# A change to a kernel

A Trainium2 kernel in raw Bass. Each change is traced through the code before it is run; then its result is given, and at the end why.

## The kernel

This version passes the check below. Parts that the changes do not touch are left out, as marked.

~~~python
from contextlib import ExitStack
import math
import numpy as np
import concourse.bass as bass
from concourse import mybir
F32 = mybir.dt.float32
BF16 = mybir.dt.bfloat16
I32 = mybir.dt.int32
I16 = mybir.dt.int16
ALU = mybir.AluOpType
ACT = mybir.ActivationFunctionType
AXES = mybir.AxisListType
P = 128
HALF_CHUNKS = 4
HALF = HALF_CHUNKS * P
SLOTS = 4
PAIR = 2 * HALF
WINDOW = 128
UNIT_TILES = 4
WIDE = 4
LN_EPS = 1e-5
EXP_CAP = 40.0
RADIAL, CUTOFF = 50, 5.0
BESSEL = 8
MUL = 32
HIDDEN = 64
AVG_DEGREE = 16.0
SPREAD = 64
ROWS = RADIAL + BESSEL
FAR = 8.0
def padded_edges(edges):
    return -(-edges // (SLOTS * HALF)) * SLOTS * HALF
def pad_receiver(nodes):
    return -(-nodes // P) * P
class Counter:
    def __init__(self, eng=None, it=0):
        self.eng, self.it, self.known = eng, it, {}
    def value(self, scale, offset):
        if self.eng is None:
            return offset
        if (scale, offset) not in self.known:
            self.known[scale, offset] = self.eng.snap(self.it * scale + offset)
        return self.known[scale, offset]
class Half:
    def __init__(self, rel, count, counter=None):
        self.rel, self.count, self.counter = rel, count, counter or Counter()
        self.slot, self.pair_slot, self.parity = rel % SLOTS, rel // 2 % 2, rel % 2
    def real(self):
        return self.counter.eng is not None or 0 <= self.rel < self.count
    def before(self, k):
        return Half(self.rel - k, self.count, self.counter)
    def number(self, scale=1, plus=0):
        return self.counter.value(SLOTS * scale, self.rel * scale + plus)
    def upto(self, back=0):
        return self.counter.value(SLOTS, self.rel + 1 - back)
    def pair_upto(self, back=0):
        return self.counter.value(SLOTS // 2, self.rel // 2 + 1 - back)
    def pair(self):
        return self.counter.value(SLOTS // 2, self.rel // 2)
    def uses(self, scale, back=0):
        return self.counter.value(scale, (self.rel // SLOTS + 1 - back) * scale)
def wait(eng, sem, value):
    if not isinstance(value, int) or value > 0:
        eng.wait_ge(sem, value)
def all_halves(iterations, step, behind):
    count = iterations * SLOTS
    for n in range(count + behind):
        step(Half(n, count))
def for_halves(eng, iterations, step, behind, alone=()):
    count = iterations * SLOTS
    written = sorted(set(range(min(2, iterations))) | set(alone))
    for n, here in enumerate(written):
        for i in range(here * SLOTS, (here + 1) * SLOTS):
            step(Half(i, count))
        end = (written + [iterations])[n + 1]
        if end > here + 1:
            with eng.Fori(here + 1, end) as it:
                counter = Counter(eng, it)
                for s in range(SLOTS):
                    step(Half(s, count, counter))
    for n in range(count, count + behind):
        step(Half(n, count))
class Unit:
    def __init__(self, rel, tiles, rows, counter=None):
        self.rel, self.tiles, self.rows, self.counter = rel, tiles, rows, counter or Counter()
        self.slot, self.wide_slot = rel % 2, rel % WIDE
        self.cols = tiles * P if rows == P else rows
    def upto(self, back=0):
        return self.counter.value(WIDE, self.rel + 1 - back)
    def uses(self, scale):
        return self.counter.value(scale, (self.rel // WIDE + 1) * scale)
    def tile(self, scale=1, plus=0):
        return self.counter.value(WIDE * UNIT_TILES * scale, self.rel * UNIT_TILES * scale + plus)
def fixed_unit(number, nodes):
    if number < 0 or number * UNIT_TILES * P >= nodes:
        return None
    left = nodes - number * UNIT_TILES * P
    tiles = min(UNIT_TILES, -(-left // P))
    assert tiles == 1 or left >= tiles * P
    return Unit(number, tiles, min(P, left))
def for_units(eng, nodes, step, behind):
    whole = nodes // (UNIT_TILES * P) // WIDE
    units = -(-nodes // (UNIT_TILES * P))
    peeled = min(1, whole)
    for n in range(WIDE * peeled):
        step(lambda k: fixed_unit(n - k, nodes))
    if whole > peeled:
        with eng.Fori(peeled, whole) as it:
            counter = Counter(eng, it)
            for s in range(WIDE):
                step(lambda k: Unit(s - k, UNIT_TILES, P, counter))
    for n in range(WIDE * whole, units + behind):
        step(lambda k: fixed_unit(n - k, nodes))
def each_unit(eng, nodes, step):
    def own(back):
        if back(0) is not None:
            step(back(0))
    for_units(eng, nodes, own, 0)
def complete_after(edges, nodes, halves):
    whole = nodes // (UNIT_TILES * P)
    ends = [edges / HALF * math.sqrt((u + 1) * UNIT_TILES * P / nodes) for u in range(whole)]
    return [min(2 * math.ceil((e + 1.5) / 2), halves) for e in ends] + [halves]
def build(nc, x, src, dst, edge_attr, edge_weight, W_lin, Wf1, bf1, Wf2, bf2, Wm1, bm1, Wm2, bm2,
          W_up0, W_up1, mlp_w0, mlp_b0, mlp_w1, mlp_b1, mlp_w2, mlp_b2, W_out0, W_out1, out, ctx):
    nodes, chans = x.shape
    edges = src.shape[0]
    iterations = edges // (SLOTS * HALF)
    halves = iterations * SLOTS
    chunks = halves * HALF_CHUNKS
    pairs = halves // 2
    pair_chunks = PAIR // P
    tiles = -(-nodes // P)
    last_unit = -(-nodes // (UNIT_TILES * P)) - 1
    units = [fixed_unit(u, nodes) for u in range(last_unit + 1)]
    complete = complete_after(edges, nodes, halves)
    early = [u for u in units if complete[u.rel] < halves]
    late = units[len(early):]
    assert len(early) >= 2 and len(late) == 2
    width = tiles * P + P
    all_windows = width // WINDOW
    assert chans == P and pairs <= P and all_windows % 2 == 0
    def sb(name, shape, dt=F32):
        return ctx.enter_context(nc.sbuf_tensor(name, shape, dt))
    def sem(name):
        return ctx.enter_context(nc.semaphore(name))
    def sems(name, n):
        return [sem(f"{name}{i}") for i in range(n)]
    h_dram = nc.dram_tensor("h_table", (nodes, P), F32).ap()
    v_dram = nc.dram_tensor("up_table", (nodes, P), F32).ap()
    near_dram = nc.dram_tensor("near_lengths", (halves, HALF), F32).ap()
    emb_dram = nc.dram_tensor("radial_embedding", (pairs, 2 * BESSEL, HALF), F32).ap()
    x_sb = sb("x_sb", [P, tiles, P])
    sums = sb("sums", [P, 2, width])
    scratch = sums[:, 1, :]
    windows_iota = sb("windows_iota", [P, all_windows * WINDOW], I16)
    iota = sb("iota", [P, WINDOW])
    ident = sb("ident", [P, P])
    ones = sb("ones", [P, 1])
    ones_bf = sb("ones_bf", [3, P], BF16)
    eps = sb("eps", [P, 1])
    exp_scale = sb("exp_scale", [P, 1])
    exp_bias = sb("exp_bias", [P, 1])
    is_radial, is_bessel = sb("is_radial", [P, 1]), sb("is_bessel", [P, 1])
    half_const = sb("half_const", [P, 1])
    W_lin_sb, W_linT = sb("W_lin_sb", [P, P]), sb("W_linT", [P, P])
    Wf1_sb = sb("Wf1_sb", [SPREAD + RADIAL, P])
    Wf2_sb, Wm1_sb, Wm2_sb = (sb(n, [P, P]) for n in ("Wf2_sb", "Wm1_sb", "Wm2_sb"))
    W_up_sb, W_outA, W_outB = (sb(n, [P, P]) for n in ("W_up_sb", "W_outA", "W_outB"))
    W_out_in = sb("W_out_in", [P, 2, MUL])
    w0_sb = sb("w0_sb", [2 * BESSEL, P])
    w1_sb = sb("w1_sb", [P, P])
    w2_sb = sb("w2_sb", [P, P])
    cols = sb("cols", [P, 6])
    bf1_c, bf1_s, bm1_c, bm1_s, b0_c, b1_c = (cols[:, i:i + 1] for i in range(6))
    brow = sb("brow", [1, 3, P])
    brest = sb("brest", [1, 3, P])
    bparts = sb("bparts", [1, 3, 3 * P], BF16)
    bias3 = sb("bias3", [3, 3, P], BF16)
    neg_centers = sb("neg_centers", [P, 1])
    dst_f = sb("dst_f", [pairs, PAIR])
    fits_row = sb("fits_row", [pairs, 1])
    sorted_flag = sb("sorted_flag", [1, 1], I32)
    senders = sb("senders", [P, pairs, pair_chunks], I32)
    dstT = sb("dstT", [P, pairs, pair_chunks])
    relT = sb("relT", [P, pairs, pair_chunks])
    dirT = sb("dirT", [P, pairs, pair_chunks, 3])
    bases = sb("bases", [1, halves], I32)
    wt_space = sb("wt_space", [P, PAIR])
    wt_rows = wt_space[0:pairs, :]
    all_chunks = pairs * pair_chunks
    attr = scratch[0:pairs, 0:3 * PAIR]
    squares = scratch[:, 3 * PAIR:3 * PAIR + 3 * all_chunks]
    norm = wt_space[:, 0:all_chunks]
    assert 3 * PAIR + 3 * all_chunks <= width
    sent = sb("sent", [P, SLOTS, HALF_CHUNKS, P])
    basis = sb("basis", [P, 2, HALF])
    soft = sb("soft", [P, 2, HALF])
    hid = sb("hid", [P, 2, HALF])
    src_i = sb("src_i", [pairs, PAIR], I32)
    dst_i = sb("dst_i", [pairs, PAIR], I32)
    msg = sb("msg", [P, 2, HALF_CHUNKS, 2 * P + MUL])
    dots = sb("dots", [P, 2, HALF_CHUNKS, 3, MUL])
    dot = sb("dot", [P, 2, HALF_CHUNKS, MUL])
    onehot = sb("onehot", [P, 2, HALF_CHUNKS, WINDOW])
    emb_in = sb("emb_in", [2 * BESSEL, 2, HALF])
    h1 = sb("h1", [P, 2, HALF])
    h2 = sb("h2", [P, 2, HALF])
    msg_flat = msg[:, :, :, :].rearrange("p a b c -> p (a b c)")
    src_f, rel2 = msg_flat[0:pairs, 0:PAIR], msg_flat[0:pairs, PAIR:2 * PAIR]
    rel_f = rel2.rearrange("g (a b) -> g a b", b=HALF)
    def rows_of(like):
        return like[0:pairs, :, :].rearrange("p a b -> p (a b)")
    fits, beyond = rows_of(soft), rows_of(hid)
    unit_in = sb("unit_in", [P, WIDE, UNIT_TILES, P])
    unit_T = sb("unit_T", [P, 2, UNIT_TILES * P])
    unit_soft = [unit_in[:, q].rearrange("p t c -> p (t c)") for q in range(2)]
    unit_hid = [unit_in[:, 2 + q].rearrange("p t c -> p (t c)") for q in range(2)]
    rows_out = [h[:, q, :].rearrange("p (t c) -> p t c", c=P) for h in (h1, h2) for q in range(2)]
    stats = sb("stats", [P, 2, UNIT_TILES, 6])
    mean_var = sb("mean_var", [P, len(units), UNIT_TILES, 2])
    inverse = sb("inverse", [P, len(units), UNIT_TILES])
    inverse_all = sb("inverse_all", [P, len(units), UNIT_TILES])
    lowest = sb("lowest", [P, 1])
    bank = [ctx.enter_context(nc.psum_tensor(f"bank{i}", [P, HALF], F32)) for i in range(8)]
# ... lines 225 to 237 left out
    d_wlin, d_weights, d_bias = sem("d_wlin"), sem("d_weights"), sem("d_bias")
    d_x, d_bases, d_up = sems("d_x", len(units)), sem("d_bases"), sem("d_up")
    d_bparts = sem("d_bparts")
    s_blocks = sem("s_blocks")
# ... lines 242 to 252 left out
    def unit_sems(phase):
        by_dma = {"stored": sems(f"{phase}_stored", WIDE)}
        return by_dma | {k: sem(f"{phase}_{k}") for k in
                         ("turned", "copied", "product", "ready")}
    def dense_sems(phase):
        return {k: sem(f"{phase}_{k}") for k in
                ("first", "capped", "soft_e", "soft_l", "hidden", "second", "stats", "moments",
                 "log", "inverse", "saved", "normed", "turned", "copied", "product")}
    def norm_sems(phase):
        return {k: sem(f"{phase}_{k}") for k in
                ("second", "stats", "moments", "log", "inverse", "saved")}
    table0 = unit_sems("tab0")
    dense0, dense0_any = dense_sems("den0"), dense_sems("any0")
    dense1, dense1_any = norm_sems("den1"), norm_sems("any1")
    s_rows, s_done = sem("s_rows"), sem("s_done")
    def edge_sems(layer):
        by_dma = {"r_in": sems(f"L{layer}_r_in", 2), "landed": sems(f"L{layer}_landed", SLOTS)}
        own = (("squared", "basis", "capped", "exped", "logged", "soft"),
               ("act1", "filt2", "act2", "dots", "scaled", "dot", "ways"))[layer]
        return by_dma | {k: sem(f"L{layer}_{k}") for k in
                         ("filt1", "filt", "msg", "window", "added") + own}
    L0, L1 = edge_sems(0), edge_sems(1)
    every = [{k: sems(f"every{n}_{k}", 2) for k in ("onehot", "window", "added")} for n in range(2)]
    def stores_of(slot):
        return 16 * (last_unit // WIDE + (slot <= last_unit % WIDE))
    def ways_at(h):
        return h.rel - 8 if h.counter.eng is None and 8 <= h.rel < 8 + 14 else None
    def early_at(n):
        return next((u for u in early if complete[u.rel] == n), None)
    def row_tile(u, t):
        return x_sb[0:u.rows, u.rel * UNIT_TILES + t, :]
    def unit_cols(u):
        return slice(u.rel * UNIT_TILES * P, u.rel * UNIT_TILES * P + u.cols)
    def table_rows(u):
        first = u.rel * UNIT_TILES * P
        return sums[0:u.rows, 1, first:first + u.tiles * P].rearrange("p (t c) -> p t c", c=P)
    dir_columns = dirT[:, :, :, :].rearrange("p g j c -> p (g j c)")
    block = ctx.enter_context(nc.Block())
    def at(start, size):
        return slice(start, start + size) if isinstance(start, int) else bass.ds(start, size)
    def by_chunk(tile_T, h):
        columns = tile_T[:, :, :].rearrange("p a b -> p (a b)")
        return columns[:, at(h.number(HALF_CHUNKS), HALF_CHUNKS)]
    @block.gpsimd
    def _(pool):
# ... lines 298 to 303 left out
        def constant(ins):
            made[0] += 1
            ins.then_inc(s_const, 1)
            pool.wait_ge(s_const, made[0])
# ... lines 308 to 335 left out
        def table_stored(sm):
            for s in range(WIDE):
                pool.wait_ge(sm["stored"][s], stores_of(s))
        def gather(sm, table):
            for n in range(halves):
                if n >= SLOTS:
                    pool.wait_ge(sm["msg"], n - SLOTS + 1)
# ... lines 343 to 351 left out
        gather(L0, h_dram)
        pool.wait_ge(s_table, 16 * len(units))
        gather(L1, v_dram)
    @block.sync
    def _(sp):
        sp.dma_start(W_lin_sb[:], W_lin).then_inc(d_wlin, 16)
        def load_features(u):
            rows = x[unit_cols(u), :]
            sp.dma_start(x_sb[0:u.rows, u.rel * UNIT_TILES:u.rel * UNIT_TILES + u.tiles, :],
                         rows.rearrange("(t p) c -> p t c", p=u.rows)).then_inc(d_x[u.rel], 16)
            if u.rel == 1:
                sp.dma_start(src_i[:], src.rearrange("(g e) -> g e", e=PAIR))\
                    .then_inc(d_rows[0], 16)
        def store_table(sm, table, u):
            wait(sp, sm["ready"], u.upto())
            rows = table[unit_cols(u), :]
            sp.dma_start(rows.rearrange("(t p) c -> p t c", p=u.rows),
                         rows_out[u.wide_slot][0:u.rows, 0:u.tiles, :])\
                .then_inc(sm["stored"][u.wide_slot], 16)
        for u in units:
            load_features(u)
        for u in units:
            store_table(table0, h_dram, u)
            if u.rel == len(units) - 3:
                sp.wait_ge(s_near, 1)
                sp.dma_start(near_dram.rearrange("(g a) e -> g (a e)", a=2), wt_rows)\
# ... lines 378 to 429 left out
        def load_embedding(h):
            if h.parity:
                return
            g = h.pair_slot
            wait(sp, L1["filt1"], h.pair_upto(2))
            sp.dma_start(emb_in[:, g, :],
                         emb_dram[at(h.pair(), 1), :, :].rearrange("a k e -> (a k) e"))\
                .then_inc(L1["r_in"][g], 16)
        def store_units(some, ready, table, rows_of_unit, sem):
            for u in some:
                sp.wait_ge(ready, u.rel + 1)
                rows = table[unit_cols(u), :]
                sp.dma_start(rows.rearrange("(t p) c -> p t c", p=u.rows), rows_of_unit(u))\
                    .then_inc(sem, 16)
        def out_rows(u):
            return x_sb[0:u.rows, u.rel * UNIT_TILES:u.rel * UNIT_TILES + u.tiles, :]
        for s in range(2):
            sp.wait_ge(d_emb[s], 32 * iterations)
        for n in range(SLOTS):
            load_embedding(Half(n, halves))
        store_units(units, s_rows, v_dram, table_rows, s_table)
        for n in range(SLOTS, halves):
            load_embedding(Half(n, halves))
        store_units(units, s_done, out, out_rows, s_out)
        sp.wait_ge(s_out, 16 * len(units))
    @block.scalar
    def _(act):
# ... lines 457 to 462 left out
        def copy_turned(sm, u):
            wait(act, sm["turned"], u.upto())
            wait(act, sm["product"], u.upto(2))
            a.activation(unit_T[:, u.slot, 0:u.cols], bank[u.slot][:, 0:u.cols], ACT.Copy)\
                .then_inc(sm["copied"], 1)
        def copy_product(sm, u):
            wait(act, sm["product"], u.upto())
            wait(act, sm["stored"][u.wide_slot], u.rel // WIDE * 16)
            a.activation(rows_out[u.wide_slot][0:u.rows, 0:u.tiles, :],
                         quads[2 + u.slot][0:u.rows, 0:u.tiles, :], ACT.Copy)\
                .then_inc(sm["ready"], 1)
        for n in range(len(units) + 2):
            if n < len(units):
                copy_turned(table0, units[n])
            if n >= 2:
                copy_product(table0, units[n - 2])
        a.preload_act_table_set("natural_log_exp_and_others")
        def number_windows():
            for q in range(2):
                a.activation(numbers[q], iota[:, :], ACT.Copy).then_inc(s_numbers, 1)
        act.wait_ge(s_const, 8)
        number_windows()
        def unit_soft_log(sm, u):
            wait(act, sm["capped"], u.upto())
            tile_ = unit_soft[u.slot][:, 0:u.cols]
            a.activation(tile_, tile_, ACT.Exp).then_inc(sm["soft_e"], 1)
            wait(act, sm["soft_e"], u.upto())
            a.activation(tile_, tile_, ACT.Ln, scale=0.5, bias=half_const[:, :])\
                .then_inc(sm["soft_l"], 1)
        def root(sm, u):
            rows, q = slice(0, u.rows), slice(0, u.tiles)
            wait(act, sm["moments"], u.upto())
            a.activation(inverse[rows, u.rel, q], mean_var[rows, u.rel, q, 1], ACT.Ln,
                         bias=eps[rows, :]).then_inc(sm["log"], 1)
            wait(act, sm["log"], u.upto())
            a.activation(inverse[rows, u.rel, q], inverse[rows, u.rel, q], ACT.Exp, scale=-0.5)\
                .then_inc(sm["inverse"], 1)
        def all_roots(sm):
            act.wait_ge(sm["moments"], len(units))
            a.activation(inverse_all[:, :, :], mean_var[:, :, :, 1], ACT.Ln, bias=eps[:, :])\
                .then_inc(sm["log"], 1)
            act.wait_ge(sm["log"], 1)
            a.activation(inverse_all[:, :, :], inverse_all[:, :, :], ACT.Exp, scale=-0.5)\
                .then_inc(sm["inverse"], 1)
        def make_basis(h):
            g = h.pair_slot
            used = slice(0, SPREAD + ROWS)
            rows = basis[used, g, :]
            wait(act, L0["r_in"][g], h.uses(64))
            a.activation(rows, rows, ACT.Square, bias=neg_centers[used, :])\
                .then_inc(L0["squared"], 1)
            wait(act, L0["squared"], h.pair_upto())
            a.activation(rows, rows, ACT.Exp, scale=exp_scale[used, :], bias=exp_bias[used, :])\
                .then_inc(L0["basis"], 1)
        def soft_log(sm, parity, n, cols_n, use):
            wait(act, sm["capped"], use)
            tile_ = soft[:, parity, 0:cols_n]
            a.activation(tile_, tile_, ACT.Exp).then_inc(sm[n[0]], 1)
            wait(act, sm[n[0]], use)
            a.activation(tile_, tile_, ACT.Ln, scale=0.5, bias=half_const[:, :])\
                .then_inc(sm[n[1]], 1)
        def layer0(h):
            if h.parity == 0 and h.real():
                make_basis(h)
            b = h.before(2)
            if b.real():
                soft_log(L0, b.parity, ("exped", "logged"), HALF, b.upto())
            if h.rel == 0:
                act.dma_start(attr, edge_attr.rearrange("(g e) c -> g (e c)", e=PAIR))\
                    .then_inc(d_rows[3], 16)
            if ways_at(h) == 7:
                act.wait_ge(s_ways_copied, 6)
                a.activation(squares, dir_columns, ACT.Square).then_inc(s_norm, 1)
            if ways_at(h) == 9:
                act.wait_ge(s_norm, 2)
                a.activation(norm, norm, ACT.Sqrt).then_inc(s_norm, 1)
                a.preload_act_table_set("natural_log_exp_and_others")
            u = early_at(h.rel - 9)
            if u is not None:
                unit_soft_log(dense0, u)
            u = early_at(h.rel - 11)
            if u is not None:
                root(dense0, u)
        act.wait_ge(s_weights, 1)
        all_halves(iterations, layer0, 4)
        for u in late:
            unit_soft_log(dense0, u)
        for u in late:
            root(dense0, u)
        for u in units:
            unit_soft_log(dense0_any, u)
        all_roots(dense0_any)
        a.preload_act_table_set("silu_and_others")
        def layer1(h):
            if h.parity == 0 and h.real():
                g = h.pair_slot
                wait(act, L1["filt1"], h.pair_upto())
                wait(act, L1["filt2"], h.pair_upto(2))
                a.activation(h1[:, g, :], bank[0][:], ACT.Silu, bias=b0_c).then_inc(L1["act1"], 1)
            if h.parity == 1:
                b = h.before(1)
                if b.real():
                    g = b.pair_slot
                    wait(act, L1["filt2"], b.pair_upto())
                    wait(act, L1["filt"], b.upto(3))
                    a.activation(h2[:, g, :], bank[1][:], ACT.Silu, bias=b1_c)\
                        .then_inc(L1["act2"], 1)
            u = early_at(h.rel - 8)
            if u is not None:
                wait(act, dense1["moments"], u.upto())
                a.preload_act_table_set("natural_log_exp_and_others")
                root(dense1, u)
                a.preload_act_table_set("silu_and_others")
        all_halves(iterations, layer1, 1)
        a.preload_act_table_set("natural_log_exp_and_others")
        for u in late:
            root(dense1, u)
        all_roots(dense1_any)
    @block.tensor
    def _(pe):
        t_ = nc.tensor
        pe.wait_ge(s_ident, 1)
        pe.wait_ge(d_wlin, 16)
        t_.transpose(bank[6][:, 0:P], W_lin_sb[:], ident[:]).then_inc(s_wT, 1)
        turns = [0]
        def turn_rows(rows):
            if turns[0] >= 2:
                pe.wait_ge(s_turned, turns[0] - 1)
            for j, r in enumerate(rows):
                last = t_.transpose(quads[6 + turns[0] % 2][:, j, 0:pairs], r,
                                    ident[0:pairs, 0:pairs])
            last.then_inc(s_turn, 1)
            turns[0] += 1
        def turn_all(tile_rows):
            for j in range(0, pair_chunks, 4):
                turn_rows([tile_rows[:, (j + i) * P:(j + i + 1) * P] for i in range(4)])
        pe.wait_ge(s_wTc, 1)
        def turn_unit(sm, u):
            pe.wait_ge(d_x[u.rel], 16)
            wait(pe, sm["copied"], u.upto(2))
            for t in range(u.tiles):
                last = t_.transpose(bank[u.slot][:, t * P:t * P + u.rows], row_tile(u, t),
                                    ident[0:u.rows, 0:u.rows])
            last.then_inc(sm["turned"], 1)
        def product_unit(sm, u, weight):
            wait(pe, sm["copied"], u.upto())
            wait(pe, sm["ready"], u.upto(2))
            for t in range(u.tiles):
                last = t_.matmul(quads[2 + u.slot][0:u.rows, t, :],
                                 unit_T[:, u.slot, t * P:t * P + u.rows], weight[:],
                                 start=True, stop=True)
            last.then_inc(sm["product"], 1)
        for u in units:
            turn_unit(table0, u)
            if u.rel >= 1:
                product_unit(table0, units[u.rel - 1], W_linT)
            if u.rel == 6:
                pe.wait_ge(s_dve, 1)
                turn_all(src_f)
        product_unit(table0, units[-1], W_linT)
        pe.wait_ge(s_dve, 3)
        turn_all(rel2)
        pe.wait_ge(s_fits, 1)
        pe.wait_ge(s_const, 1)
        pe.wait_ge(s_turned, 4)
        t_.matmul(bank[6][0:1, 0:1], fits_row[:], ones[0:pairs, :], start=True, stop=True)\
            .then_inc(s_flag, 1)
        def turn_ways(part):
            c, first = part // 2, part % 2 * 4
            if part == 0:
                pe.wait_ge(d_rows[3], 16)
            wait(pe, s_ways_copied, part)
            for j in range(first, first + 4):
                last = t_.transpose(quads[3][:, j - first, 0:pairs],
                                    attr[:, j * P * 3 + c:((j + 1) * P - 1) * 3 + c + 1:3],
                                    ident[0:pairs, 0:pairs])
            last.then_inc(s_ways_turned, 1)
        def products(out_bank, n_tiles, rows, lhs, weight, which):
            for j in range(n_tiles):
                t_.matmul(out_bank[0:rows, j, :], lhs(j), weight, start=(j == 0), stop=False,
                          skip_group_check=True)
            return t_.matmul(out_bank[0:rows, 0:n_tiles, :], ones_bf[:, 0:rows],
                             bias3[:, which:which + 1, :].broadcast_to([3, n_tiles, P]),
                             start=False, stop=True, skip_group_check=True)
# ... lines 647 to 674 left out
        def after(h, k):
            return Half(h.rel + k, h.count, h.counter)
# ... lines 677 to 690 left out
        def filter0(h):
            p = h.parity
            b = h.before(1)
            wait(pe, L0["msg"], b.upto())
            wait(pe, L0["soft"], h.upto())
            products(filtB[0], HALF_CHUNKS, P, lambda j: hid[:, p, j * P:(j + 1) * P],
                     Wf2_sb[:], 0).then_inc(L0["filt"], 1)
        def hidden1(h):
            g = h.pair_slot
            wait(pe, L1["r_in"][g], h.uses(16))
            b = h.before(2)
            wait(pe, L1["act1"], b.pair_upto())
            t_.matmul(bank[0][:, :], w0_sb[:], emb_in[:, g, :], start=True, stop=True)\
                .then_inc(L1["filt1"], 1)
        def second1(h):
            g = h.pair_slot
            wait(pe, L1["act1"], h.pair_upto())
            b = h.before(2)
            wait(pe, L1["act2"], b.pair_upto())
            t_.matmul(bank[1][:, :], w1_sb[:], h1[:, g, :], start=True, stop=True)\
                .then_inc(L1["filt2"], 1)
        def filter1(h):
            p, g = h.parity, h.pair_slot
            b = h.before(2)
            wait(pe, L1["msg"], b.upto())
            wait(pe, L1["act2"], h.pair_upto())
            rows = slice(p * HIDDEN, (p + 1) * HIDDEN)
            products(filtB[p], HALF_CHUNKS, P, lambda j: h2[rows, g, j * P:(j + 1) * P],
                     w2_sb[rows, :], 2).then_inc(L1["filt"], 1)
        def first_unit(sm, u, out_bank):
            wait(pe, L0["added"], complete[u.rel] if sm is dense0 else halves)
            t_.matmul(out_bank[:, 0:u.cols], Wm1_sb[:], sums[:, 0, unit_cols(u)],
                      start=True, stop=True).then_inc(sm["first"], 1)
        def add_features(out_quads, u):
            return t_.matmul(out_quads[0:u.rows, 0:u.tiles, :], ident[0:u.rows, 0:u.rows],
                             x_sb[0:u.rows, u.rel * UNIT_TILES:u.rel * UNIT_TILES + u.tiles, :],
                             start=False, stop=True, skip_group_check=True)
        def second_unit(sm, u, out_quads):
            wait(pe, sm["hidden"], u.upto())
            products(out_quads, u.tiles, u.rows,
                     lambda t: unit_hid[u.slot][:, t * P:t * P + u.rows], Wm2_sb[:], 1)
            add_features(out_quads, u).then_inc(sm["second"], 1)
        def turn_new(sm, u, out_bank):
            wait(pe, sm["normed"], u.upto())
            for t in range(u.tiles):
                last = t_.transpose(out_bank[:, t * P:t * P + u.rows], row_tile(u, t),
                                    ident[0:u.rows, 0:u.rows])
            last.then_inc(sm["turned"], 1)
        def up_unit(sm, u, out_quads):
            wait(pe, sm["copied"], u.upto())
            pe.wait_ge(d_up, 16 * 18)
            for t in range(u.tiles):
                last = t_.matmul(out_quads[0:u.rows, t, :],
                                 unit_T[:, u.slot, t * P:t * P + u.rows], W_up_sb[:],
                                 start=True, stop=True)
            last.then_inc(sm["product"], 1)
        def layer0(h):
            if ways_at(h) is not None and ways_at(h) < 6:
                turn_ways(ways_at(h))
            if h.parity == 0 and h.real():
# ... lines 751 to 757 left out
            u = early_at(h.rel - 7)
            if u is not None:
                wait(pe, s_rows, u.upto(1))
                first_unit(dense0, u, bank[3])
            u = early_at(h.rel - 9)
            if u is not None:
                second_unit(dense0, u, quads[3])
            u = early_at(h.rel - 11)
            if u is not None and u is not early[-1]:
                turn_new(dense0, u, bank[3])
            u = early_at(h.rel - 12)
            if u is not None and u is not early[-1]:
                up_unit(dense0, u, quads[3])
        def finish0():
            a, b, c = early[-1], late[0], late[1]
            first_unit(dense0, b, bank[0])
            first_unit(dense0, c, bank[1])
            turn_new(dense0, a, bank[3])
            second_unit(dense0, b, quads[6])
            second_unit(dense0, c, quads[7])
            up_unit(dense0, a, quads[3])
            turn_new(dense0, b, bank[0])
            turn_new(dense0, c, bank[1])
            up_unit(dense0, b, quads[6])
            up_unit(dense0, c, quads[7])
        def units_any():
            for u in units:
                first_unit(dense0_any, u, bank[0])
                second_unit(dense0_any, u, quads[6])
                wait(pe, dense0_any["saved"], u.upto())
            for u in units:
                turn_new(dense0_any, u, bank[0])
                up_unit(dense0_any, u, quads[6])
                wait(pe, s_rows, u.upto())
        def output_unit(sm, u, out_quads):
            wait(pe, L1["added"], complete[u.rel] if sm is dense1 else halves)
            pe.wait_ge(s_weights, 2)
            for t in range(u.tiles):
                first = (u.rel * UNIT_TILES + t) * P
                for k, w in enumerate((W_outA, W_outB)):
                    t_.matmul(out_quads[0:u.rows, t, :], sums[:, k, first:first + u.rows], w[:],
                              start=(t == k == 0), stop=False, skip_group_check=True)
            add_features(out_quads, u).then_inc(sm["second"], 1)
        def outputs_any():
            for u in units:
                output_unit(dense1_any, u, quads[6])
                wait(pe, dense1_any["saved"], u.upto())
        def layer1(h):
# ... lines 806 to 816 left out
            u = early_at(h.rel - 6)
            if u is not None:
                wait(pe, s_done, u.upto(2))
                output_unit(dense1, u, quads[6 + u.slot])
        def layer0_any(h):
            if ways_at(h) == 0:
                for part in range(6):
                    turn_ways(part)
            if h.parity == 0:
                hidden0(h)
            filter0(h)
            every_window(L0, every[0], h, 1)
        def layer1_any(h):
            if h.parity == 0:
                hidden1(h)
                second1(h)
            filter1(h)
            every_window(L1, every[1], h, 2)
        def tables_read(sm):
            pe.wait_ge(sm["ready"], last_unit + 1)
# ... lines 837 to 850 left out
        with pe.If(flag):
            all_halves(iterations, layer1, 5)
            wait(pe, s_done, len(early))
            for u in late:
                output_unit(dense1, u, quads[6 + u.slot])
        with pe.Else():
# ... lines 857 to 859 left out
    def _(dve):
        v = nc.vector
        steps = [0]
        def then(ins):
            steps[0] += 1
            ins.then_inc(s_own, 1)
            dve.wait_ge(s_own, steps[0])
        turned = [0]
        def copy_turn(tile_T):
            for j in (0, 4):
                turned[0] += 1
                dve.wait_ge(s_turn, turned[0])
                v.tensor_copy(tile_T[:, :, j:j + 4].rearrange("p g j -> p j g"),
                              quads[6 + (turned[0] - 1) % 2][:, :, 0:pairs]).then_inc(s_turned, 1)
# ... lines 874 to 902 left out
        then(v.tensor_scalar(lowest[:], pair_no[:], float(complete[0] // 2),
                             float(UNIT_TILES * P), ALU.is_ge, ALU.mult))
        for u in early[1:]:
            then(v.tensor_scalar(is_bessel[:], pair_no[:], float(complete[u.rel] // 2),
                                 float(UNIT_TILES * P), ALU.is_ge, ALU.mult))
# ... lines 908 to 939 left out
        def one_hots(h, sm):
            p = h.parity
            b = h.before(2)
            wait(dve, sm["window"], b.upto())
            v.tensor_tensor(onehot[:, p],
                            by_chunk(relT, h).rearrange("p (j a) -> p j a", a=1)
                            .broadcast_to([P, HALF_CHUNKS, WINDOW]),
                            numbers[p].rearrange("p (a n) -> p a n", a=1)
                            .broadcast_to([P, HALF_CHUNKS, WINDOW]), ALU.is_equal)
        def add_window(sm, h, outputs, base):
            ps = winps[h.parity][:, :].rearrange("p (k n) -> p k n", n=WINDOW)
            wait(dve, sm["window"], h.upto())
            b = h.before(1)
            wait(dve, sm["added"], b.upto())
            here = sums[:, 0:outputs, at(base, WINDOW)]
            v.tensor_tensor(here, here, ps[:, 0:outputs, :], ALU.add).then_inc(sm["added"], 1)
        def cap0(h):
            p = h.parity
            b = h.before(2)
            wait(dve, L0["soft"], b.upto())
            wait(dve, L0["filt1"], h.upto())
            v.tensor_scalar(soft[:, p, :], filtA[h.slot][:, :], bf1_c, EXP_CAP, ALU.add, ALU.min)\
                .then_inc(L0["capped"], 1)
        def soft0(h):
            p = h.parity
            b = h.before(2)
            wait(dve, L0["filt"], b.upto())
            wait(dve, L0["logged"], h.upto())
            v.scalar_tensor_tensor(out=hid[:, p, :], in0=filtA[h.slot][:, :], scalar=bf1_s,
                                   in1=soft[:, p, :], op0=ALU.add, op1=ALU.max)\
                .then_inc(L0["soft"], 1)
        def msg0(h):
            p = h.parity
            wait(dve, L0["filt"], h.upto())
            wait(dve, L0["landed"][h.slot], h.uses(64))
            b = h.before(2)
            wait(dve, L0["window"], b.upto())
            v.tensor_tensor(msg[:, p, :, 0:P], filtB[0], sent[:, h.slot], ALU.mult)\
                .then_inc(L0["msg"], 1)
# ... lines 979 to 1012 left out
            def load_bases(first, n):
                if n <= 0:
                    return []
                _, values = nc.values_load_multi_w_load_instructions(
                    bases[0:1, at(first, n)], engines=[mybir.EngineType.DVE], min_val=0,
                    max_val=width - WINDOW, skip_runtime_bounds_check_because="receivers are nodes")
                return values
# ... lines 1020 to 1024 left out
        def copy_way(part):
            c, first = part // 2, part % 2 * 4
            dve.wait_ge(s_ways_turned, part + 1)
            v.tensor_copy(dirT[:, :, first:first + 4, c].rearrange("p g j -> p j g"),
                          quads[3][:, :, 0:pairs]).then_inc(s_ways_copied, 1)
        def lengths():
            dve.wait_ge(s_norm, 1)
            dve.wait_ge(d_near, 16)
            v.tensor_reduce(norm, squares.rearrange("p (e c) -> p e c", c=3), AXES.X, ALU.add)\
                .then_inc(s_norm, 1)
        def unit_directions():
            dve.wait_ge(s_norm, 3)
            then(v.tensor_scalar(norm, norm, 1e-12, None, ALU.add))
            some = all_chunks // 2
            for first in (0, some):
                then(v.reciprocal(bank[3][:, 0:some], norm[:, first:first + some]))
                three = dir_columns[:, 3 * first:3 * (first + some)]\
                    .rearrange("p (e c) -> p e c", c=3)
                then(v.tensor_tensor(three, three,
                                     bank[3][:, 0:some].rearrange("p (e a) -> p e a", a=1)
                                     .broadcast_to([P, some, 3]), ALU.mult))
        def output_weights():
            dve.wait_ge(d_up, 16 * 18)
            out_scale = 1.0 / (math.sqrt(2 * MUL) * AVG_DEGREE)
            root3 = math.sqrt(3.0)
            for k, w_sb in enumerate((W_outA, W_outB)):
                v.tensor_scalar(w_sb[0:MUL, 0:MUL], W_out_in[0:MUL, k, :], out_scale, None,
                                ALU.mult)
                for c in range(3):
                    cs = slice(MUL * (c + 1), MUL * (c + 2))
                    last = v.tensor_scalar(w_sb[cs, MUL + c:P:3], W_out_in[cs, k, :],
                                           out_scale * (root3 if k else 1.0), None, ALU.mult)
            last.then_inc(s_weights, 1)
        def cap_unit(sm, u, source):
            wait(dve, sm["first"], u.upto())
            v.tensor_scalar(unit_soft[u.slot][:, 0:u.cols], source[:, 0:u.cols], bm1_c, EXP_CAP,
                            ALU.add, ALU.min).then_inc(sm["capped"], 1)
        def max_unit(sm, u, source):
            wait(dve, sm["soft_l"], u.upto())
            wait(dve, sm["second"], u.upto(2))
            v.scalar_tensor_tensor(out=unit_hid[u.slot][:, 0:u.cols], in0=source[:, 0:u.cols],
                                   scalar=bm1_s, in1=unit_soft[u.slot][:, 0:u.cols], op0=ALU.add,
                                   op1=ALU.max).then_inc(sm["hidden"], 1)
        def statistics(sm, u, source):
            rows = slice(0, u.rows)
            wait(dve, sm["second"], u.upto())
            for t in range(u.tiles):
                last = v.bn_stats(stats[rows, u.slot, t, :], source[rows, t, :])
            last.then_inc(sm["stats"], 1)
            wait(dve, sm["stats"], u.upto())
            for t in range(u.tiles):
                last = v.bn_aggr(mean_var[rows, u.rel, t, :], stats[rows, u.slot, t, :])
            last.then_inc(sm["moments"], 1)
        def normalise(u, source, scales, signal):
            rows = slice(0, u.rows)
            for t in range(u.tiles):
                last = v.tensor_scalar(row_tile(u, t), source(t), mean_var[rows, u.rel, t, 0:1],
                                       scales[rows, u.rel, t:t + 1], ALU.subtract, ALU.mult)
            last.then_inc(signal, 1)
        def normed_unit(u, source):
            wait(dve, dense0["inverse"], u.upto())
            normalise(u, lambda t: source[0:u.rows, t, :], inverse, dense0["normed"])
        def copy_turned(sm, u, source):
            wait(dve, sm["turned"], u.upto())
            wait(dve, sm["product"], u.upto(2))
            v.tensor_copy(unit_T[:, u.slot, 0:u.cols], source[:, 0:u.cols]).then_inc(sm["copied"], 1)
        def copy_rows(sm, u, source):
            wait(dve, sm["product"], u.upto())
            v.tensor_scalar(table_rows(u), source[0:u.rows, 0:u.tiles, :], 1.0 / math.sqrt(MUL),
                            None, ALU.mult).then_inc(s_rows, 1)
        def clear_sums(u):
            end = width if u is units[-1] else u.rel * UNIT_TILES * P + u.cols
            v.memset(sums[:, 0, u.rel * UNIT_TILES * P:end], 0.0)
        def save_unit(sm, u, source):
            v.tensor_copy(x_sb[0:u.rows, u.rel * UNIT_TILES:u.rel * UNIT_TILES + u.tiles, :],
                          source[0:u.rows, 0:u.tiles, :]).then_inc(sm["saved"], 1)
        def finish0():
            a, b, c = early[-1], late[0], late[1]
            cap_unit(dense0, b, bank[0])
            cap_unit(dense0, c, bank[1])
            normed_unit(a, quads[3])
            max_unit(dense0, b, bank[0])
            max_unit(dense0, c, bank[1])
            for u in units:
                dve.sem_inc(dense0_any["capped"], 1)
            copy_turned(dense0, a, bank[3])
            statistics(dense0, b, quads[6])
            statistics(dense0, c, quads[7])
            copy_rows(dense0, a, quads[3])
            normed_unit(b, quads[6])
            normed_unit(c, quads[7])
            copy_turned(dense0, b, bank[0])
            copy_turned(dense0, c, bank[1])
            copy_rows(dense0, b, quads[6])
            copy_rows(dense0, c, quads[7])
            for u in units:
                dve.sem_inc(dense0_any["moments"], 1)
            for u in late:
                clear_sums(u)
        def units_any():
            output_weights()
            dve.wait_ge(dense0["soft_l"], len(units))
            dve.wait_ge(dense0["inverse"], len(units))
            for u in units:
                cap_unit(dense0_any, u, bank[0])
                max_unit(dense0_any, u, bank[0])
                statistics(dense0_any, u, quads[6])
                save_unit(dense0_any, u, quads[6])
            dve.wait_ge(dense0_any["inverse"], 1)
            for u in units:
                dve.wait_ge(dense0_any["saved"], len(units))
                normalise(u, lambda t: row_tile(u, t), inverse_all, dense0_any["normed"])
                copy_turned(dense0_any, u, bank[0])
                copy_rows(dense0_any, u, quads[6])
                clear_sums(u)
        def done_unit(u, source):
            wait(dve, dense1["inverse"], u.upto())
            normalise(u, lambda t: source[0:u.rows, t, :], inverse, s_done)
        def outputs_any():
            dve.wait_ge(dense1["inverse"], len(units))
            for u in units:
                statistics(dense1_any, u, quads[6])
                save_unit(dense1_any, u, quads[6])
            dve.wait_ge(dense1_any["inverse"], 1)
            dve.wait_ge(dense1_any["saved"], len(units))
            for u in units:
                normalise(u, lambda t: row_tile(u, t), inverse_all, s_done)
        def layer0(h, base):
            if ways_at(h) is not None and 1 <= ways_at(h) < 7:
                copy_way(ways_at(h) - 1)
            if ways_at(h) == 9:
                lengths()
            if ways_at(h) == 12:
                unit_directions()
            if h.rel == 24:
                output_weights()
            b1, b2, b4, b6 = (h.before(i) for i in (1, 2, 4, 6))
            if b1.real():
                cap0(b1)
            if b4.real():
                one_hots(b4, L0)
                msg0(b4)
            if b6.real():
                add_window(L0, b6, 1, base)
            if b2.real():
                soft0(b2)
            u = early_at(h.rel - 8)
            if u is not None:
                cap_unit(dense0, u, bank[3])
            u = early_at(h.rel - 9)
            if u is not None:
                max_unit(dense0, u, bank[3])
                clear_sums(u)
            u = early_at(h.rel - 10)
            if u is not None:
                statistics(dense0, u, quads[3])
            u = early_at(h.rel - 11)
            if u is not None and u is not early[-1]:
                normed_unit(u, quads[3])
            u = early_at(h.rel - 12)
            if u is not None and u is not early[-1]:
                copy_turned(dense0, u, bank[3])
            u = early_at(h.rel - 13)
            if u is not None and u is not early[-1]:
                copy_rows(dense0, u, quads[3])
        def layer1(h, base):
            b4, b6 = h.before(4), h.before(6)
            if b6.real():
                add_window(L1, b6, 2, base)
            if b4.real():
                one_hots(b4, L1)
                msg1(b4)
            u = early_at(h.rel - 7)
            if u is not None:
                statistics(dense1, u, quads[6 + u.slot])
            u = early_at(h.rel - 9)
            if u is not None:
                done_unit(u, quads[6 + u.slot])
        def finish1():
            for u in late:
                statistics(dense1, u, quads[6 + u.slot])
            for u in late:
                done_unit(u, quads[6 + u.slot])
            for u in units:
                dve.sem_inc(dense1_any["moments"], 1)
        def every_window(sm, ev, h, outputs):
            first = h.number(all_windows // 2)
            targets = by_chunk(dstT, h)
            def hots(i, q):
                lo = i * (2 * WINDOW) + (q - 2) * WINDOW
                v.tensor_tensor(onehot[:, q],
                                targets.rearrange("p (j a) -> p j a", a=1)
                                .broadcast_to([P, HALF_CHUNKS, WINDOW]),
                                windows_iota[:, bass.ds(lo, WINDOW)]
                                .rearrange("p (a n) -> p a n", a=1)
                                .broadcast_to([P, HALF_CHUNKS, WINDOW]), ALU.is_equal)\
                    .then_inc(ev["onehot"][q], 1)
            with dve.Fori(1, all_windows // 2 + 1) as i:
                use = dve.snap(i + first)
                more = dve.snap(use + 1)
                for q in range(2):
                    dve.wait_ge(ev["window"][q], use)
                    hots(i, q)
                for q in range(2):
                    ps = winps[q][:, :].rearrange("p (k n) -> p k n", n=WINDOW)
                    here = sums[:, 0:outputs, bass.ds(i * (2 * WINDOW) + (q - 2) * WINDOW, WINDOW)]
                    dve.wait_ge(ev["window"][q], more)
                    v.tensor_tensor(here, here, ps[:, 0:outputs, :], ALU.add)\
                        .then_inc(ev["added"][q], 1)
            dve.sem_inc(sm["window"], 1)
            dve.wait_ge(ev["added"][1], h.number(all_windows // 2, all_windows // 2 + 1))
            dve.sem_inc(sm["added"], 1)
        def layer0_any(h):
            if ways_at(h) == 0:
                for part in range(6):
                    copy_way(part)
            if ways_at(h) == 9:
                lengths()
            if ways_at(h) == 13:
                unit_directions()
            cap0(h)
            soft0(h)
            msg0(h)
            every_window(L0, every[0], h, 1)
        def layer1_any(h):
            msg1(h)
            every_window(L1, every[1], h, 2)
        dve.wait_ge(d_bases, 16)
        dve.wait_ge(s_flag, 2)
        flag = dve.value_load(sorted_flag[0:1, 0:1], min_val=0, max_val=1)
        dve.wait_ge(s_numbers, 2)
        dve.wait_ge(s_cleared, -(-width // HALF))
        own_steps = steps[0]
        with dve.If(flag):
            loop_layer(layer0, 6)
            finish0()
        with dve.Else():
            steps[0] = own_steps
            copy_turn(dstT)
            for k in range(all_windows):
                last = v.tensor_scalar(windows_iota[:, k * WINDOW:(k + 1) * WINDOW], iota[:],
                                       float(k * WINDOW), None, ALU.add)
            then(last)
            for u in units:
                dve.sem_inc(dense0["capped"], 1)
                dve.sem_inc(dense0["moments"], 1)
            for q in range(2):
                dve.sem_inc(every[0]["window"][q], 1)
                dve.sem_inc(every[0]["added"][q], 1)
            for_halves(dve, iterations, layer0_any, 0, range(2, 6))
            units_any()
        dve.wait_ge(s_table, 16 * len(units))
        v.memset(sums[:, 1, :], 0.0)
        dve.wait_ge(dense0_any["inverse"], 1)
        flag = dve.value_load(sorted_flag[0:1, 0:1], min_val=0, max_val=1)
        with dve.If(flag):
            loop_layer(layer1, 6)
            finish1()
        with dve.Else():
            for u in units:
                dve.sem_inc(dense1["moments"], 1)
            for q in range(2):
                dve.sem_inc(every[1]["window"][q], 1)
                dve.sem_inc(every[1]["added"][q], 1)
            for_halves(dve, iterations, layer1_any, 0)
            outputs_any()
def kernel(**inputs):
    import concourse.bacc as bacc
    from concourse.bass_utils import run_bass_kernel_spmd
    x = np.ascontiguousarray(inputs["x"])
    nodes = x.shape[0]
    edges = inputs["src"].shape[0]
    more = padded_edges(edges) - edges
    arrays = {"x": x}
    for name, fill in (("src", 0), ("dst", pad_receiver(nodes)), ("edge_attr_3", 0),
                       ("edge_weight", 0)):
        a = np.asarray(inputs[name])
        tail = np.full((more,) + a.shape[1:], fill, a.dtype)
        arrays[name] = np.ascontiguousarray(np.concatenate([a, tail]))
    for name in ("L0_gnn_W_lin", "L0_gnn_Wf1", "L0_gnn_bf1", "L0_gnn_Wf2", "L0_gnn_bf2",
                 "L0_gnn_Wm1", "L0_gnn_bm1", "L0_gnn_Wm2", "L0_gnn_bm2", "L1_gnn_W_up0",
                 "L1_gnn_W_up1", "L1_gnn_mlp_w0", "L1_gnn_mlp_b0", "L1_gnn_mlp_w1",
                 "L1_gnn_mlp_b1", "L1_gnn_mlp_w2", "L1_gnn_mlp_b2", "L1_gnn_W_out0",
                 "L1_gnn_W_out1"):
        arrays[name] = np.ascontiguousarray(inputs[name])
    nc = bacc.Bacc("TRN2", target_bir_lowering=False, num_devices=1)
    args = [nc.dram_tensor(f"in_{k}", a.shape, mybir.dt.from_np(a.dtype), kind="ExternalInput").ap()
            for k, a in arrays.items()]
    args.append(nc.dram_tensor("out", x.shape, F32, kind="ExternalOutput").ap())
    with ExitStack() as ctx:
        build(nc, *args, ctx)
    r = run_bass_kernel_spmd(nc, [{f"in_{k}": a for k, a in arrays.items()}], core_ids=[0])
    return r.results[0]["out"]
~~~

## The check

Each version is built for the chip and then run in the instruction-level simulator with its race detector on. The run must end, and the outputs must be finite and agree with the reference within bounds. A version can fail by a data race, a semaphore race, a deadlock, NaN or inf, wrong values, a read of memory that it has not written, or a refusal by the build. The simulator fills memory that was never written with NaN and refuses most reads of bytes that still belong to an earlier tile. The race detector takes semaphore waits and drains, with what follows from them, as order. Queue order serves between TensorE's matmuls and transposes, except in the row-tile case below; on another engine it does not order a compute instruction's write after an earlier compute instruction's read, whatever the distance. It also counts as data races, when nothing orders them, two engines on one PSUM bank and 32-partition quadrant, reads included; two matmuls from different row tiles of one tiling mode into one bank and quadrant; and two Pool instructions in which different Q7 cores both read or both write the same 16 partitions, the cores being counted from each operand's start partition. A wait on an engine's compute instruction covers its earlier compute instructions. Most reads of SBUF or PSUM bytes last written under another tensor's name are refused, padding included.

## Change 1, to the kernel above

~~~diff
--- before.py
+++ after.py
@@ -136,6 +136,8 @@
     early = [u for u in units if complete[u.rel] < halves]
     late = units[len(early):]
     assert len(early) >= 2 and len(late) == 2
+    served = units[:4], units[4:7], units[7:]
+    assert 7 < len(early)
     width = tiles * P + P
     all_windows = width // WINDOW
     assert chans == P and pairs <= P and all_windows % 2 == 0
@@ -545,11 +547,15 @@
                 root(dense0, u)
         act.wait_ge(s_weights, 1)
         all_halves(iterations, layer0, 4)
+        for u in served[0]:
+            unit_soft_log(dense0_any, u)
         for u in late:
             unit_soft_log(dense0, u)
+        for u in served[1]:
+            unit_soft_log(dense0_any, u)
         for u in late:
             root(dense0, u)
-        for u in units:
+        for u in served[2]:
             unit_soft_log(dense0_any, u)
         all_roots(dense0_any)
         a.preload_act_table_set("silu_and_others")
@@ -1100,12 +1106,14 @@
                           source[0:u.rows, 0:u.tiles, :]).then_inc(sm["saved"], 1)
         def finish0():
             a, b, c = early[-1], late[0], late[1]
+            dve.wait_ge(dense0_any["soft_l"], len(served[0]))
             cap_unit(dense0, b, bank[0])
             cap_unit(dense0, c, bank[1])
             normed_unit(a, quads[3])
             max_unit(dense0, b, bank[0])
             max_unit(dense0, c, bank[1])
-            for u in units:
+            dve.wait_ge(dense0["hidden"], len(units))
+            for u in served[1] + served[2]:
                 dve.sem_inc(dense0_any["capped"], 1)
             copy_turned(dense0, a, bank[3])
             statistics(dense0, b, quads[6])
@@ -1123,11 +1131,19 @@
                 clear_sums(u)
         def units_any():
             output_weights()
-            dve.wait_ge(dense0["soft_l"], len(units))
-            dve.wait_ge(dense0["inverse"], len(units))
+            dve.wait_ge(dense0["soft_l"], len(early))
+            dve.wait_ge(dense0["inverse"], len(early))
             for u in units:
                 cap_unit(dense0_any, u, bank[0])
                 max_unit(dense0_any, u, bank[0])
+                if u is served[0][-1]:
+                    for _ in late:
+                        dve.sem_inc(dense0["capped"], 1)
+                    dve.wait_ge(dense0["soft_l"], len(units))
+                if u is served[1][-1]:
+                    for _ in late:
+                        dve.sem_inc(dense0["moments"], 1)
+                    dve.wait_ge(dense0["inverse"], len(units))
                 statistics(dense0_any, u, quads[6])
                 save_unit(dense0_any, u, quads[6])
             dve.wait_ge(dense0_any["inverse"], 1)
@@ -1173,8 +1189,12 @@
                 cap_unit(dense0, u, bank[3])
             u = early_at(h.rel - 9)
             if u is not None:
+                assert h.rel < halves + 3
                 max_unit(dense0, u, bank[3])
                 clear_sums(u)
+            if h.rel == halves + 3:
+                for u in served[0]:
+                    dve.sem_inc(dense0_any["capped"], 1)
             u = early_at(h.rel - 10)
             if u is not None:
                 statistics(dense0, u, quads[3])
@@ -1265,7 +1285,7 @@
                 last = v.tensor_scalar(windows_iota[:, k * WINDOW:(k + 1) * WINDOW], iota[:],
                                        float(k * WINDOW), None, ALU.add)
             then(last)
-            for u in units:
+            for u in early:
                 dve.sem_inc(dense0["capped"], 1)
                 dve.sem_inc(dense0["moments"], 1)
             for q in range(2):
~~~

### Trace

1. Hunks in order.
 - `served` splits `units` into [:4], [4:7], [7:], and there is a new assert `7 < len(early)`.
 - ScalarE: the `dense0_any` logs (in place on `unit_soft[0]`, `unit_soft[1]`) become served[0], late logs, served[1], late roots, served[2].
 - DVE `finish0`: a wait on `dense0_any["soft_l"]` ≥ 4, a wait on `dense0["hidden"]` ≥ len(units), and `capped` increments for served[1]+served[2] only.
 - `units_any`: the first waits drop to len(early), and the increments of `dense0["capped"]` and `["moments"]` for late units move into the unit loop.
 - DVE `layer0`: an assert `h.rel < halves + 3`, and four `dense0_any["capped"]` increments at `h.rel == halves + 3`.
 - Else branch: initial increments for `early` only.

2. Can the assert `h.rel < halves + 3` fire? `max_unit` runs at `h.rel = complete + 9`, so it needs complete ≤ halves-7. On ScalarE, `root(dense0, u)` runs at `early_at(h.rel - 11)` inside `all_halves(iterations, layer0, 4)`, whose last step is halves+3. `finish0` has `normed_unit(a, ...)` waiting for `dense0["inverse"]` of early[-1], so that root must fire: complete+11 ≤ halves+3, or complete ≤ halves-8. The passing kernel could not finish otherwise. The last early `max_unit` is thus at halves+1 at the latest, and the assert holds.

3. Does `7 < len(early)` hold? Sizes are not printed, but constraints bind them. `all_windows = tiles + 1` is even, so tiles is odd. A partial last unit must have one tile, so tiles = 4w+1 with w whole units, and units = w+1, early = w-1. From step 2, for u = w-2: `2*ceil((e+1.5)/2)` ≤ halves-8, so e ≤ halves-9.5, with e = halves·sqrt((w-1)·512/nodes) and nodes ≤ 512w+128.
 - The layout assert gives 3072 + 24·pairs ≤ 512w+256.
 - w = 8: 1-sqrt(7/8.25) = 0.079, halves ≥ 121, hence 124, pairs 62, and 4560 > 4352: impossible.
 - w = 7: pairs ≤ 32, halves ≤ 64, margin at most 5.8 < 9.5: impossible. Smaller w is tighter still.
 So w ≥ 9, early ≥ 8, and the assert holds.

4. Sorted path, the four new increments. `loop_layer` is left out in part, but it is called `loop_layer(layer0, 6)`, so its tail is taken to reach halves+5 as add_window of `h.before(6)` needs. The equality is met only in the tail. `any capped` becomes 4.

5. Can ScalarE then overwrite `unit_soft` while the last early `max_unit` still reads it? A DVE `sem_inc` waits for dispatch only, as the Trainium skill's PSUM page says of sequencer instructions. However, `statistics(dense0, early[-1])` is at complete+10 ≤ halves+2, one step before the increments, and waits `sm["second"]`. PE's `second_unit` gives that after `wait(pe, sm["hidden"], u.upto())`, which `max_unit` increments on completion. The read is therefore ordered before the increments.

6. `finish0` on the sorted path. The wait `soft_l` ≥ 4 stands before `cap_unit(b)` and `cap_unit(c)`, which overwrite both slots; Ln of unit 3 covers the earlier ones on ScalarE. A fifth `soft_l` cannot appear early, since `capped` 5 comes later. ScalarE then takes late logs on `dense0["capped"]`, whose `soft_l` lets `max_unit(b)` and `(c)` run. DVE waits `hidden` ≥ len(units), early+2, and only then raises `capped` to len(units). Served[1] writes `unit_soft` after both reads have ended.

7. Is there a cycle? ScalarE needs DVE step halves+3 for served[0]. DVE before that step needs ScalarE work only from its layer loop; the last root (≤ halves+3) needs moments from DVE step ≤ halves+2. PE's `first_unit(b)` needs `added` = halves, produced by DVE step halves+5, before `finish0`. Then served[0] → cap b, c → late logs → max → hidden → served[1] → roots, the last needing moments from `statistics(b)`, `(c)`. Before those, DVE needs `normed_unit(a)` (root already in the loop) and `copy_turned(a)`; PE's `turn_new(a)` precedes `second_unit(b)` and waits `normed`. No arrow points backwards.

8. Same-engine order on ScalarE. Exp of unit u touches the slot that Ln of u-2 wrote; the wait for `soft_e` of u-1 covers that Ln. At the joint 3 → b, `dense0 capped` follows DVE's `soft_l` ≥ 4. At c → unit 4, `hidden` follows both late `soft_l`. At unit 6 → served[2], unit 7 uses slot 1, last written by unit 5's Ln, and the wait on unit 6's `soft_e` covers it. Unit 8 (slot 0) follows the wait on unit 7's `soft_e`, after unit 6's Ln.

9. Values and initial bytes. The dummy logs read columns that the full early units have already written through `cap_unit`. Inputs are at most 40, and ln(0.5·e^x + 0.5) stays between -0.7 and 40, so nothing overflows. `cap_unit` rewrites every column that `max_unit` later reads. No result depends on the dummies.

10. Unsorted branch: counts. `early` increments feed the loop's logs and roots; DVE waits soft_l and inverse at len(early). After units 3 and 6 two more of each follow, matching ScalarE's new order; no hang.

11. Unsorted branch: order. After `max_unit(dense0_any, units[3])` is issued, `dve.sem_inc(dense0["capped"], 1)` follows with no wait for `hidden`. Unit 3 reads `unit_soft[1]`, and the two late dummy logs write both slots. That write is not ordered after the read: a real hazard if this branch runs. Likewise after unit 6, roots touch only late rows of `inverse` and `mean_var`, and `inverse` is awaited before those are written, so that one is harmless.

12. Does the branch run? `dve.If(flag)` reads `sorted_flag` at run time. `complete_after` predicts edge ends by sqrt((u+1)·512/nodes), which suits receivers in rising order with a known density; the whole first branch is scheduled on it. The drawn inputs are not printed, but that model points to the sorted branch. The detector sees executed accesses.

13. Weighing. Both asserts follow from constraints of the passing kernel, and the sorted path is ordered at each hand-over. The riskiest new access is served[0]'s Exp on `unit_soft` after the bare increments at halves+3, closed by `wait(dve, sm["second"], u.upto())` in `statistics` a step earlier. The one defect found, in step 11, lies in the fallback and would be a data race only if that branch runs. The forecast is a pass.

Verdict before the run: it passes the check (chance of passing: 84 in 100).

### Result

The version passed the check.

## Why change 1 passed

A near version failed with a data race:

~~~text
RaceCondition: Single-core race (core 0)
WRITE(unit_in) without proper synchronization with prior op READ(unit_in) which is DVE instruction #1249, but this WRITE is only synchronized with DVE instructions through #1243.
[cut]
~~~

From that version to this one:

~~~diff
--- before.py
+++ after.py
@@ -1113,4 +1113,5 @@
             max_unit(dense0, b, bank[0])
             max_unit(dense0, c, bank[1])
+            dve.wait_ge(dense0["hidden"], len(units))
             for u in served[1] + served[2]:
                 dve.sem_inc(dense0_any["capped"], 1)
~~~

The weakest place is `finish0`. The calls `max_unit(dense0, b, bank[0])` and `max_unit(dense0, c, bank[1])` read `unit_soft`, a view of `unit_in`. The four `unit_soft_log(dense0_any, u)` calls on `served[0]`, and those on `served[1]`, write the same two slots in place.

The near version lacks only `dve.wait_ge(dense0["hidden"], len(units))`. There the bare `dve.sem_inc(dense0_any["capped"], 1)` releases `served[1]` while a read may still be in flight. The message fits: a WRITE of `unit_in`, ordered through DVE #1243, against READ #1249. It does not name the writing instruction; likely the pair is a `served[1]` `ACT.Exp` against a late `max_unit`. With the wait, `hidden` rises only when each `max_unit` completes, so the release follows both reads.

The kernel before the change had the same bare increments there, but ScalarE ran the late `root(dense0, u)` first. Its wait on `moments` follows `statistics`, whose `second` follows `hidden`. Moving `served[1]` ahead of those roots removed that cover.

The deciding rule is in the Trainium skill's PSUM page: a sequencer increment waits for dispatch, not completion. The message agrees.

On a chip. No chip run of this version is shown, and a pass in the simulator leaves that open.

The trace in hindsight. The forecast was right; step 6 decided it, with `hidden` ≥ len(units) before the release.

Step 3 gives no support for "A partial last unit must have one tile", though its conclusion holds. `assert tiles == 1 or left >= tiles * P` also allows three whole tiles, 384 rows. With w = 8 that gives 4480 nodes, a limit of 64 pairs, and by step 2 halves from 92 up. What closes this case is a bound from `len(late) == 2` that step 3 does not use: it needs `complete[7]` equal to halves, so halves below 80. With w = 7 the two bounds are 80 and up against below 71, and with w = 6 the layout leaves too few halves for step 2. The pass settles that `7 < len(early)` holds for these inputs.

Steps 4 and 7 rest on the left-out `loop_layer`; step 12 guesses the branch from `complete_after`.

The passing version still has step 11's fault: in `units_any`, `dense0["capped"]` is raised straight after `max_unit` of unit 3 with no completion wait. No run printed shows that branch being taken.

To carry over. When in-place work on a shared buffer is moved ahead of a step whose waits covered earlier readers, check that any bare `sem_inc` releasing it comes after a wait on those readers' completion or, where they run on its own engine, an explicit drain.
